# A change to a kernel

A Trainium2 kernel in raw Bass. Each change is traced through the code before it is run; then its result is given, and at the end why.

## The inputs

From the reference program:

~~~python
kernel_name = 'mk_conv_seq_d2_conv_nchw256_r2_6fe9de'
~~~

The reference program's inputs, by name, type and shape:

~~~text
x: float32 [8, 128, 32, 32]
L0_conv_norm_w: float32 [128]
L0_conv_norm_b: float32 [128]
L0_conv_wq: float32 [128, 128]
L0_conv_bq: float32 [128]
L0_conv_wk: float32 [128, 128]
L0_conv_bk: float32 [128]
L0_conv_wv: float32 [128, 128]
L0_conv_bv: float32 [128]
L0_conv_wp: float32 [128, 128]
L0_conv_bp: float32 [128]
L1_conv_w1: float32 [49, 32]
L1_conv_b1: float32 [32]
L1_conv_w2: float32 [32, 3]
L1_conv_b2: float32 [3]
L1_conv_wr: float32 [128, 128]
~~~

## The kernel

This version passes the check below. Parts that the changes do not touch are left out, as marked.

~~~python
from contextlib import ExitStack
import numpy as np
import concourse.bass as bass
from concourse import mybir
F32 = mybir.dt.float32
F32R = mybir.dt.float32r
ALU = mybir.AluOpType
ACT = mybir.ActivationFunctionType
AX = mybir.AxisListType
B, C, SIDE = 8, 128, 32
N = SIDE * SIDE
P = 128
HALF = 512
TILES = N // P
# ... lines 15 to 17 left out
TAPS = 7
NK = TAPS * TAPS
KEPS = 1e-8
NZ = 7
CH = 16 * NZ
NF = (NK + 1) // 2
UA = 2 * CH + 2 * NF
UB = 4 * NZ
UR = UA + TILES * UB
UO = CH
def ana_cols(t):
    def pair(k):
        return 2 * UA + UB * (2 * k + 1)
    own = min(t, TILES - 1 - t)
# ... lines 32 to 37 left out
UW = sum(2 * UA + UB * (2 * k + 1) for k in range(TILES // 2))
# ... lines 39 to 42 left out
K_MID, K_LO, K_ROWS = 32, 64, 96
# ... lines 44 to 50 left out
ML_P2, ML_P = 0, 1
ML_ABS, ML_BIG = 3, 5
ML_TINY, ML_RB = 6, 7
ML_S, ML_A = 8, 10
ML_SQ, ML_N2, ML_NR = 12, 14, 15
ML_M, ML_D = 16, 17
# ... lines 57 to 59 left out
ML_UV = 25
ML_LAM, ML_L2 = 27, 28
ML_E, ML_K, ML_RS = 29, 30, 31
# ... lines 63 to 68 stand in the diff
    def rounded(v):
        bits = v.view(np.uint32)
# ... lines 71 to 74 left out
def shape_tables():
# ... lines 76 to 86 left out
        for row in range(SIDE):
# ... lines 88 to 93 left out
    centre = taps[:NF]
    for t in range(TILES):
        start, _, at = ana_cols(t)
        over = start + UO - at
        own = start + UA + UB * t if t < TILES // 2 else start
        for hl in range(4):
            hh = 4 * t + hl
            for w in range(SIDE):
                row = hl * SIDE + w
# ... lines 103 to 128 left out
    gam = np.zeros((K_ROWS, GAM + NK * NK))
# ... lines 130 to 134 left out
    for row in range(CH):
# ... lines 136 to 155 left out
def attention_filter_kernel(nc, x, norm_w, norm_b, wq, bq, wk, bk, wv, bv, wp, bp, w1, b1, w2, b2,
# ... lines 157 to 159 left out
    with ExitStack() as ctx:
        def sb(name, shape, dt=F32):
            return ctx.enter_context(nc.sbuf_tensor(name, shape, dt))
# ... lines 163 to 166 left out
        def over(*groups):
            held = []
            for names in groups[:-1]:
                with ExitStack() as phase:
# ... lines 171 to 181 stand in the diff
         RTH, RTL, VTH, VTL, GH, GL, V3, KB, GF, G3C, _,
         ZH, ZL, ZF, _, KHAT, KX, _) = over(
# ... lines 184 to 215 left out
        MINUS_HALF, ONE = sb("MINUS_HALF", [P, 1]), sb("ONE", [P, 1])
        PLUS_HALF = sb("PLUS_HALF", [P, 1])
        UNUSED = sb("UNUSED", [P, 1])
        NMX, RS, RI = sb("NMX", [P, 2]), sb("RS", [P, 4]), sb("RI", [P, 4])
        W1, B1, W2 = sb("W1", [NK, HID]), sb("B1", [HID, 1]), sb("W2", [HID, 3])
        B2 = sb("B2", [NK, 3])
        C25, W1S, HIDV = sb("C25", [NF, B]), sb("W1S", [NF, HID]), sb("HIDV", [HID, B])
        ML = sb("ML", [NK, ML_END, B])
# ... lines 224 to 229 left out
        QI, KI, VI, RI_ = 0, 1, 2, 3
        def s_bank(t):
# ... lines 232 to 251 stand in the diff
        s = {n: sem(n) for n in names}
        block = ctx.enter_context(nc.Block())
# ... lines 254 to 271 left out
        def _(sp):
            sp.dma_start(MISC[:], misc).then_inc(s["d_misc"], 16)
            for i, w in ((0, wq), (1, wk), (4, wr)):
                sp.dma_start(WRAW[:, i, :], w).then_inc(s["d_w"], 16)
            sp.wait_ge(s["d_vec"], 16 * 6)
            sp.dma_start(W1[:], w1).then_inc(s["d_mlp"], 16)
            sp.dma_start(B1[:], b1.rearrange("(c a) -> c a", a=1)).then_inc(s["d_mlp"], 16)
            sp.dma_start(W2[:], w2).then_inc(s["d_mlp"], 16)
            sp.dma_start(B2[:], b2.rearrange("(a c) -> a c", a=1).broadcast_to([NK, 3]))\
                .then_inc(s["d_mlp"], 16)
            sp.dma_start(XTF[:], xt[0]).then_inc(s["d_xt"], 16)
            for b in range(1, B):
                sp.dma_start(X[:, b * N:(b + 1) * N], x_v[b]).then_inc(s["d_xs"], 16)
# ... lines 285 to 292 left out
            for h in range(2):
                half = slice(h * HALF, (h + 1) * HALF)
# ... lines 295 to 299 left out
        def _(pe):
            def mm(o, a, b_, start, stop):
                return pe.matmul(o, a, b_, start=start, stop=stop)
# ... lines 303 to 383 left out
            def out_project(p, h, nxt):
                pe.wait_ge(s["v_ol"], 2 * p + h + 1)
                if h == 0:
                    if is_later(p):
                        pe.wait_ge(s["a_ur"], p + 1)
                else:
                    pe.wait_ge(s["v_xl"], 2 * p + 1)
# ... lines 391 to 397 left out
            def x1_transposes(p, h):
# ... lines 399 to 402 left out
                ins.then_inc(s["p_xt"], 1)
            def features(t, o):
                start, width, at = ana_cols(t)
                cols = slice(start, start + width)
                for n, (a, r) in enumerate(passes(XTH[:, t, :], XTL[:, t, :],
                                                  ANH[:, cols], ANL[:, cols])):
                    ins = pe.matmul(o[:, at:at + width], a, r, start=t == FIRST and n == 0,
                                    stop=t == LAST and n == 2, skip_group_check=True)
                return ins
            def analysis(p):
                pe.wait_ge(s["v_xl"], 2 * p + 2)
                pe.wait_ge(s["d_ana"], 32)
# ... lines 415 to 417 left out
            def rt(n):
                pe.wait_ge(s["g_rst"], 2 * n + 2)
                if n > 0:
# ... lines 421 to 426 stand in the diff
                ins.then_inc(s["p_rt"], 1)
            def r3(n):
# ... lines 429 to 435 stand in the diff
                    d_ = slice((2 + c) * P, (3 + c) * P)
                    for a, r in passes(SPH[0:CH, w], SPL[0:CH, w], RTH[0:CH, d_], RTL[0:CH, d_]):
                        ins = mm(bank(5)[:, 0:P], a, r, m == 0, m == 5)
                        m += 1
                ins.then_inc(s["p_r3"], 1)
            def v3(n):
# ... lines 442 to 450 stand in the diff
                    if i >= 2:
                        if i == 2:
                            pe.wait_ge(s["v_v3l"], n + 1)
                        w = slice(2 * P + (i - 2) * CH, 2 * P + (i - 1) * CH)
# ... lines 455 to 461 stand in the diff
                    pe.wait_ge(s["a_kbh"], n + 1)
# ... lines 463 to 468 left out
            def z(b, h):
                pe.wait_ge(s["v_vtl"], b + 1)
                pe.wait_ge(s["d_far"], 16)
                if b == 0 and h == 1:
                    pe.wait_ge(s["a_ur"], B + 1)
# ... lines 474 to 485 left out
                for m, (o, a, r) in enumerate(jobs):
                    ins = mm(o, a, r, m == 0, m == len(jobs) - 1)
                ins.then_inc(s["p_z"], 1)
            def mix(b, h, last=False):
                if last:
# ... lines 491 to 502 stand in the diff
                b0, b1 = BATCHES[g]
                for b in range(b0, b1):
                    ins = mm(o[0:NF, C25_AT + b - b0:C25_AT + b - b0 + 1],
                             R[:, b * UR + UO + 2 * CH + NF:b * UR + UO + UA],
                             MISC[:, M_MEAN:M_MEAN + 1], True, True)
                ins.then_inc(s["p_c25"], 1)
            def hidden(g, o):
                b0, b1 = BATCHES[g]
                pe.wait_ge(s["v_c25"], g + 1)
                mm(o[0:HID, HID_AT:HID_AT + b1 - b0], W1S[:], C25[:, b0:b1], True, True)\
                    .then_inc(s["p_hid"], 1)
            def parameters(g, o):
                b0, b1 = BATCHES[g]
                pe.wait_ge(s["v_hid"], g + 1)
                for j in range(3):
                    at = PAR_AT + j * (b1 - b0)
                    ins = mm(o[0:NK, at:at + b1 - b0], W2[:, j:j + 1].broadcast_to([HID, NK]),
                             HIDV[:, b0:b1], True, True)
                ins.then_inc(s["p_par"], 1)
            def kernel_sum(g, o):
                b0, b1 = BATCHES[g]
                pe.wait_ge(s["a_ex"], g + 1)
                mm(o[0:NK, SUM_AT:SUM_AT + b1 - b0], MISC[0:NK, M_ONES:M_ONES + NK],
                   ML[:, ML_K, b0:b1], True, True).then_inc(s["p_sum"], 1)
            def kernel_thirds(g, o):
                b0, b1 = BATCHES[g]
                pe.wait_ge(s["v_k"], g + 1)
                for n, w in enumerate((M_SEL, M_SELT)):
                    at = K3_AT + n * (b1 - b0)
                    ins = mm(o[0:K_ROWS, at:at + b1 - b0], MISC[0:NK, w:w + K_ROWS],
                             K[:, b0:b1], True, True)
                ins.then_inc(s["p_k3"], 1)
# ... lines 535 to 557 stand in the diff
                    pe.wait_ge(s["v_wl"], 1)
                    project(0, QI, "p_q", 0)
                    project(0, KI, "p_k", N)
                for t in range(TILES):
# ... lines 562 to 570 left out
                    if prev:
                        if t == 1:
# ... lines 573 to 576 left out
                            if not nxt:
                                parameters(0, bank(MISC_BANK))
# ... lines 579 to 585 stand in the diff
                            x1_transposes(p, 0)
                        if t == 4:
                            values(p, 1, 2)
                    else:
                        if t == 3:
                            pe.wait_ge(s["d_mlp"], 16 * 4)
# ... lines 592 to 594 left out
                    if t == 4:
                        if prev:
                            pe.wait_ge(s["v_xl"], 2 * p + 1)
# ... lines 598 to 625 left out
                if not nxt:
# ... lines 627 to 700 stand in the diff
            act.dma_start(X[:, 0:N], x_v[0]).then_inc(s["d_x0"], 16)
            for i, w in ((3, wp), (2, wv)):
                act.dma_start(WRAW[:, i, :], w).then_inc(s["d_w2"], 16)
            for i, v in enumerate((norm_w, norm_b, bq, bk, bv, bp)):
                act.dma_start(VEC[:, i:i + 1], v.rearrange("(c a) -> c a", a=1))\
                    .then_inc(s["d_vec"], 16)
            act.wait_ge(s["g_one"], 2)
            act.wait_ge(s["g_zero"], 1)
            act.activation(UNUSED[:], ONE[:], ACT.Exp).then_inc(s["a_ur"], 1)
# ... lines 710 to 716 left out
            def value_hi(b, k, prev):
                act.wait_ge(s["d_xt"], 16 * b + 16)
# ... lines 719 to 724 left out
            def out_hi(p, h, pv=PV_BANK):
                act.wait_ge(s["p_pv"], 2 * p + h + 1)
                act.activation(HNH[:, h * HALF:(h + 1) * HALF], bank(pv), ACT.Identity,
                               scale=GAO[:, 0:1]).then_inc(s["a_oh"], 1)
# ... lines 729 to 751 left out
            def misc_hi(dst, done, n, out_sem):
                act.wait_ge(s[done], n)
                act.activation(dst, bank(MISC_BANK).rearrange("p (j n) -> p j n", j=4), ACT.Copy)\
                    .then_inc(s[out_sem], 1)
# ... lines 756 to 761 left out
            def g_hi(n):
                act.wait_ge(s["v_gf"], n + 1)
                if n > 0:
                    act.wait_ge(s["p_vt"], n)
                act.activation(GH[0:CH, :], GF[0:CH, :], ACT.Copy).then_inc(s["a_gh"], 1)
            def g3_copy(n):
                act.wait_ge(s["v_g3"], batch_of(n) + 1)
                if n > 0:
                    act.wait_ge(s["p_v3"], n)
                else:
                    act.wait_ge(s["g_g3z"], 1)
                act.activation(G3S.rearrange("p (s c) -> p s c", s=2)[:, :, 0:NK],
                               G3C[0:NK, n * NK:(n + 1) * NK].rearrange("p (s c) -> p s c", s=1)
                               .broadcast_to([NK, 2, NK]), ACT.Copy).then_inc(s["a_g3s"], 1)
            def khat_copy(n, h):
                act.wait_ge(s["p_kh"], 2 * n + h + 1)
                if n > 0:
                    act.wait_ge(s["g_kx"], 2 * n + h - 1)
                act.activation(KHAT[:, h * HALF:(h + 1) * HALF], bank(2 + h), ACT.Copy)\
                    .then_inc(s["a_kh2"], 1)
# ... lines 782 to 784 left out
            def z_hi(b, h):
                d_ = slice(h * HALF, (h + 1) * HALF)
                copy(ZH[:, d_], ZF[:, d_], "v_z", 2 * b + h + 1, "a_zh")
            def rt_hi(n):
                copy(RTH[0:CH, :], bank(4, HALF, CH), "p_rt", n + 1, "a_rth")
# ... lines 790 to 793 left out
            def vt_hi(n):
                copy(VTH[0:CH, :], bank(6, HALF, CH), "p_vt", n + 1, "a_vth")
            def magnitudes(g):
                b0, b1 = BATCHES[g]
# ... lines 798 to 808 stand in the diff
                b0, b1 = BATCHES[g]
                act.wait_ge(s["v_ex"], g + 1)
                act.activation(ML[:, ML_K, b0:b1], ML[:, ML_E, b0:b1], ACT.Exp, scale=-1.0)\
                    .then_inc(s["a_ex"], 1)
            def k3_hi(g, o):
                b0, b1 = BATCHES[g]
                act.wait_ge(s["p_k3"], g + 1)
                act.activation(K3[:].rearrange("p (g b) -> p g b", g=2)[:, :, b0:b1],
                               o[0:K_ROWS, K3_AT:K3_AT + 2 * (b1 - b0)]
                               .rearrange("p (g b) -> p g b", g=2), ACT.Copy)\
                    .then_inc(s["a_k3"], 1)
            def features_copy(p, bank_):
                act.wait_ge(s["p_u"], p + 1)
                act.activation(R[:, bass.ds(p * UR, UR)], bank(bank_, UR), ACT.Copy)\
                    .then_inc(s["a_ur"], 1)
# ... lines 824 to 863 left out
            def tail(p):
                et_hi(p, 7)
                out_hi(p, 0)
                k_hi(0)
# ... lines 868 to 897 stand in the diff
                if more > 1 and i != 4:
                    g3_copy(i + 2)
                if more:
# ... lines 901 to 919 stand in the diff
            TT, TS, STT = dve.tensor_tensor, dve.tensor_scalar, dve.scalar_tensor_tensor
# ... lines 921 to 938 left out
            def group_norm_c(n):
# ... lines 940 to 943 left out
                TS(GA[:], GD[:], VEC[:, 0:1], None, ALU.mult).then_inc(s["v_gn"], 1)
# ... lines 945 to 948 left out
                TS(GB[:], GS[:], -1.0, VEC[:, 1:2], ALU.mult, ALU.add).then_inc(s["v_gn"], 1)
                dve.wait_ge(s["v_gn"], 6 * n + 6)
            def bias_of(n):
                dve.wait_ge(s["p_bv"], n + 1)
                TT(BV[:, n:n + 1] if isinstance(n, int) else BV[:, bass.ds(n, 1)],
                   bank(MISC_BANK)[:, GN3_AT:GN3_AT + 1], BVP[:], ALU.add).then_inc(s["v_bv"], 1)
# ... lines 955 to 959 left out
            mb = bank(MISC_BANK)
# ... lines 961 to 1002 left out
            def et_lo(b, t):
# ... lines 1004 to 1006 left out
                for k in range(2):
                    dve.wait_ge(s["a_hi"], 2 * (TILES * b + t) + k + 1)
                    part = (slice(None), h, slice(4 * k, 4 * k + 4), slice(i * P, (i + 1) * P))
                    TT(etl[part], bank(ET_BANK + k).rearrange("p (j n) -> p j n", j=4),
                       eth[part].bitcast(F32), ALU.subtract).then_inc(s["v_lo"], 1)
            def misc_lo(lo, hi, done, n, out_sem):
                dve.wait_ge(s[done], n)
                TT(lo, bank(MISC_BANK).rearrange("p (j n) -> p j n", j=4), hi.bitcast(F32),
                   ALU.subtract).then_inc(s[out_sem], 1)
# ... lines 1016 to 1021 left out
            def residual(p, h):
                dve.wait_ge(s["p_op"], 2 * p + h + 1)
                dve.wait_ge(s["v_bv"], p + 1)
                dve.wait_ge(s["g_x1"], 2 * p + 1)
                STT(out=T[:, h * HALF:(h + 1) * HALF], in0=bank(MISC_BANK),
                    scalar=BV[:, bass.ds(p, 1)], in1=X[:, bass.ds(p * N + h * HALF, HALF)],
                    op0=ALU.add, op1=ALU.add).then_inc(s["v_x1"], 1)
            def lo(dst, full, hi, done, n, out_sem):
                dve.wait_ge(s[done], n)
                TT(dst, full, hi.bitcast(F32), ALU.subtract).then_inc(s[out_sem], 1)
            def g_full(n):
                dve.wait_ge(s["v_g1"], 2 * batch_of(n) + 2)
                if n > 0:
                    dve.wait_ge(s["v_gl"], n)
                gc = GC[:, n * 4 * NZ:(n + 1) * 4 * NZ]
                TT(GF[0:CH, :].rearrange("p (c w q) -> p c w q", c=4, w=16),
                   gc.rearrange("p (c a q) -> p c a q", c=4, a=1).broadcast_to([CH, 4, 16, NZ]),
                   MISC[0:CH, M_MASK:M_MASK + 16].rearrange("p (c w q) -> p c w q", c=1, q=1)
                   .broadcast_to([CH, 4, 16, NZ]), ALU.mult).then_inc(s["v_gf"], 1)
            def g_lo(n):
                dve.wait_ge(s["v_gf"], n + 1)
                lo(GL[0:CH, :], GF[0:CH, :], GH[0:CH, :], "a_gh", n + 1, "v_gl")
            def rt_lo(n):
                lo(RTL[0:CH, :], bank(4, HALF, CH), RTH[0:CH, :], "a_rth", n + 1, "v_rtl")
# ... lines 1046 to 1049 left out
            def z_sum(b, h):
                d_ = slice(h * HALF, (h + 1) * HALF)
                dve.wait_ge(s["p_z"], 2 * b + h + 1)
                dve.wait_ge(s["g_kx"], 2 * b + h + 1)
                if b > 0:
                    dve.wait_ge(s["g_zl"], 2 * b + h - 1)
                TT(ZF[:, d_], bank(h), KX[:, d_], ALU.add).then_inc(s["v_z"], 1)
            def z_lo_last(h):
                d_ = slice(h * HALF, (h + 1) * HALF)
                lo(ZL[:, d_], ZF[:, d_], ZH[:, d_], "a_zh", 2 * (B - 1) + h + 1, "v_zl")
# ... lines 1060 to 1066 stand in the diff
                dve.wait_ge(s["a_ur"], b1 + 1)
                TT(fr, fr, fr, ALU.mult).then_inc(s["v_m2"], 1)
                dve.wait_ge(s["v_m2"], 2 * g + 1)
                TT(fr[:, :, 0:NF], fr[:, :, 0:NF], fr[:, :, NF:2 * NF], ALU.add)\
                    .then_inc(s["v_m2"], 1)
            def centre_copy(g, o):
                b0, b1 = BATCHES[g]
                dve.wait_ge(s["p_c25"], g + 1)
                dve.tensor_copy(C25[:, b0:b1], o[0:NF, C25_AT:C25_AT + b1 - b0])\
                    .then_inc(s["v_c25"], 1)
            def hidden_relu(g, o):
                b0, b1 = BATCHES[g]
                dve.wait_ge(s["p_hid"], g + 1)
                TS(HIDV[:, b0:b1], o[0:HID, HID_AT:HID_AT + b1 - b0], B1[:, 0:1], 0.0,
                   ALU.add, ALU.max).then_inc(s["v_hid"], 1)
            ml = [0]
            def small(ins):
                ml[0] += 1
                ins.then_inc(s["v_ml"], 1)
            def settle():
                dve.wait_ge(s["v_ml"], ml[0])
            def params(g, o):
                b0, b1 = BATCHES[g]
# ... lines 1090 to 1104 stand in the diff
                if part == 1:
                    small(STT(out=m(ML_ABS, 2), in0=m(ML_P, 2), scalar=-1.0, in1=m(ML_P, 2),
                              op0=ALU.mult, op1=ALU.max))
# ... lines 1108 to 1113 left out
                    small(dve.reciprocal(m(ML_RB), m(ML_RB)))
                    settle()
# ... lines 1116 to 1135 stand in the diff
                    settle()
                    small(TT(m(ML_SC, 2), m(ML_GE, 2), wide(ML_D, 2), ALU.mult))
                    small(TT(m(ML_NN), m(ML_NN), m(ML_SQ), ALU.add))
# ... lines 1139 to 1142 left out
                    small(TT(m(ML_SC), m(ML_SC), m(ML_SGN), ALU.mult))
                    settle()
# ... lines 1145 to 1151 stand in the diff
                    small(STT(out=m(ML_UV + 1), in0=m(ML_SC), scalar=y_, in1=m(ML_UV + 1),
                              op0=ALU.mult, op1=ALU.add))
                    small(dve.reciprocal(m(ML_L2), m(ML_L2)))
# ... lines 1155 to 1159 left out
                elif part == 5:
                    small(dve.reciprocal(m(ML_LAM, 2), m(ML_LAM, 2)))
                    small(TT(m(ML_UV, 2), m(ML_UV, 2), wide(ML_RN, 2), ALU.mult))
# ... lines 1163 to 1172 stand in the diff
                small(dve.reciprocal(rs, rs))
                settle()
                TT(K[:, b0:b1], ML[:, ML_K, b0:b1], rs, ALU.mult).then_inc(s["v_k"], 1)
            def k3_lo(g, o):
                b0, b1 = BATCHES[g]
                k3 = K3[K_LO:K_ROWS, :].rearrange("p (g b) -> p g b", g=2)[:, :, b0:b1]
                lo(k3, o[K_LO:K_ROWS, K3_AT:K3_AT + 2 * (b1 - b0)]
                   .rearrange("p (g b) -> p g b", g=2), k3, "a_k3", g + 1, "v_k3")
            def g_columns(g, o):
# ... lines 1182 to 1187 stand in the diff
                                    o[0:CH, G_AT:G_AT + 4 * NZ * nb]
                                    .rearrange("p (c b) -> p c b", b=2 * nb)
                                    [:, :, k * nb:(k + 1) * nb]).then_inc(s["v_g1"], 1)
            def g3_columns(g, o):
                b0, b1 = BATCHES[g]
                nb = b1 - b0
                at = G_AT + 4 * NZ * nb
                dve.wait_ge(s["p_g3"], g + 1)
                dve.tensor_copy(G3C[0:NK, :].rearrange("p (b c) -> p c b", b=B)[:, :, b0:b1],
                                o[0:NK, at:at + NK * nb].rearrange("p (c b) -> p c b", b=nb))\
                    .then_inc(s["v_g3"], 1)
            def image(b, cur, prev, nxt):
                p = b - 1
                mb = bank(MISC_BANK)
                if not nxt:
                    magnitudes_squared(0)
                if not prev:
# ... lines 1205 to 1223 stand in the diff
                        misc_lo(XTL[:, 0:4, :], XTH[:, 0:4, :], "a_xh", 2 * p + 1, "v_xl")
                    if t == 6:
# ... lines 1226 to 1233 left out
                    if not nxt and t == 1:
                        hidden_relu(0, mb)
                    if prev and t == 1:
# ... lines 1237 to 1242 stand in the diff
                    if nxt and t == 5:
                        group_norm_b(b + 1, MISC_BANK)
# ... lines 1245 to 1275 left out
            def tail(p):
                u = bank(LAST_U_BANK)
# ... lines 1278 to 1305 stand in the diff
                if i == 1:
                    hidden_relu(1, o)
                if i == 3:
                    kernel_norm(1, o)
# ... lines 1310 to 1327 stand in the diff
                    kernel_chain(1, 4)
                if i == 3:
                    k3_lo(1, o)
                if more:
                    vt_lo(i + 1)
                if i == 1:
# ... lines 1334 to 1344 stand in the diff
            pool.memset(MINUS_HALF[:], -0.5).then_inc(s["g_one"], 1)
            pool.memset(ONE[:], 1.0).then_inc(s["g_one"], 1)
            pool.memset(PLUS_HALF[:], 0.5).then_inc(s["g_one"], 1)
            pool.memset(UNUSED[:], 0.0).then_inc(s["g_zero"], 1)
            pool.memset(GAO[:], 1.0).then_inc(s["g_x1"], 1)
            pool.wait_ge(s["g_one"], 1)
            def rstd(n):
                pool.wait_ge(s["v_gn"], 6 * n + 3)
                TT(GD[:], GS[:], MINUS_HALF[:], ALU.pow).then_inc(s["g_gn"], 1)
# ... lines 1354 to 1369 left out
            def keep_x1(p, h):
                pool.wait_ge(s["v_x1"], 2 * p + h + 1)
                pool.tensor_copy(X[:, bass.ds(p * N + h * HALF, HALF)],
                                 T[:, h * HALF:(h + 1) * HALF]).then_inc(s["g_x1"], 1)
# ... lines 1374 to 1389 left out
            def angle_root(g):
                b0, b1 = BATCHES[g]
                pool.wait_ge(s["g_one"], 3)
                pool.wait_ge(s["v_n2"], g + 1)
                TT(ML[:, ML_NR, b0:b1], ML[:, ML_N2, b0:b1],
                   PLUS_HALF[0:NK, :].broadcast_to([NK, b1 - b0]), ALU.pow)\
                    .then_inc(s["g_nr"], 1)
# ... lines 1397 to 1401 left out
            def image(b, cur, prev, nxt):
                p = b - 1
                for t in range(TILES):
# ... lines 1405 to 1415 left out
                    if prev and t == 3:
                        keep_x1(p, 0)
# ... lines 1418 to 1424 stand in the diff
                        pool.dma_start(COS[:], cos).then_inc(s["d_cos"], 16)
# ... lines 1426 to 1432 stand in the diff
                pool.memset(G3S, 0.0).then_inc(s["g_g3z"], 1)
# ... lines 1434 to 1447 stand in the diff
                if more > 2:
                    rst(i + 3)
# ... lines 1450 to 1470 left out
~~~

## The check

Each version is built for the chip and then run in the instruction-level simulator with its race detector on. The run must end, and the outputs must be finite and agree with the reference within bounds. A version can fail by a data race, a semaphore race, a deadlock, NaN or inf, wrong values, a read of memory that it has not written, or a refusal by the build. The simulator fills memory that was never written with NaN and refuses most reads of bytes that still belong to an earlier tile.

## Change 1, to the kernel above

~~~diff
--- before.py
+++ after.py
@@ -63,6 +63,7 @@
 ML_END = 32
 GAM = 2 * NZ * CH
 BATCHES = ((0, B - 2), (B - 2, B))
+SMALL = 35
 S_U = 2 * (2 * P + 2 * CH)
 S_END = S_U + 4 * HALF
 def parts(a):
@@ -171,11 +172,11 @@
                     held += [phase.enter_context(nc.sbuf_tensor(*n)) for n in names]
             return held + [sb(*n) for n in groups[-1]]
         XTF, COS = over([("XTF", [P, N], F32)], [("COS", [P, N], F32R)])
+        ANH, ANL = sb("ANH", [P, UW], F32R), sb("ANL", [P, UW], F32R)
         HNH, HNL = sb("HNH", [P, N], F32R), sb("HNL", [P, N], F32R)
         VH, VL = sb("VH", [P, TILES, P], F32R), sb("VL", [P, TILES, P], F32R)
         XTH, XTL = sb("XTH", [P, TILES, P], F32R), sb("XTL", [P, TILES, P], F32R)
         R = sb("R", [P, B * UR])
-        ANH, ANL = sb("ANH", [P, UW], F32R), sb("ANL", [P, UW], F32R)
         MISC = sb("MISC", [P, M_END])
         (E, QH, QL, KH, KL, ETH, ETL,
          SY, RST, GC, R3S, G3S, _, GAMT, _,
@@ -232,20 +233,21 @@
             return PS[:, (t % 2) * N:(t % 2 + 1) * N]
         def bank(i, n=HALF, parts=P):
             return PS[0:parts, i * HALF:i * HALF + n]
-        ET_BANK, PV_BANK, MISC_BANK = 4, 6, 7
+        ET_BANK, PV_BANK, MISC_BANK, NET_BANK = 4, 6, 7, 7
         C25_AT, HID_AT, PAR_AT, SUM_AT, K3_AT, G_AT = 0, 16, 32, 64, 96, 0
         GN1_AT, GN2_AT, GN3_AT, W1S_AT = 256, 288, 304, 320
         LAST_PV_BANK, LAST_U_BANK = 0, 1
-        MIX_BANK = (5, 7)
+        def mix_bank(b, h):
+            return bank(4 + h)
         names = """
-            d_x0 d_xs d_xt d_w d_w2 d_vec d_misc d_ana d_cos d_near d_far d_mlp d_gam d_out
+            d_x0 d_xs d_xt d_w d_w2 d_vec d_misc d_ana d_cos d_near d_far d_mlp d_gam d_gam3 d_out
             g_one g_zero p_wt v_wpt v_wt p_bvp v_bvp v_bqs a_wh v_wl p_w1s v_w1s a_root
             v_st p_gn1 p_gn2 v_gn g_gn v_t a_hh v_hl g_hl
             p_q a_qh v_ql p_k a_kh v_kl p_vf a_vh g_vl
             a_oh v_ol p_op p_bv v_bv v_gao
             p_s v_mx a_exp v_ri g_scl p_tr a_hi v_lo
             p_pv v_x1 g_x1 p_xt a_xh v_xl p_u a_ur
-            v_m2 a_mag p_c25 v_c25 p_hid v_hid p_par v_par v_ml v_n2 g_nr a_lam v_ex a_ex p_sum v_k
+            v_m2 a_mag p_c25 v_c25 p_hid v_hid p_par v_ml v_n2 g_nr a_nr a_lam v_ex a_ex p_sum v_k
             p_k3 a_k3 v_k3 g_g3z p_g1 p_g3 v_g1 v_g3
             g_rst p_rt a_rth v_rtl p_r3 a_r3 a_g3s p_v3 a_v3h v_v3l v_gf a_gh v_gl p_vt a_vth v_vtl
             a_kbh p_kh a_kh2 g_kx p_z v_z a_zh g_zl v_zl p_o v_o""".split()
@@ -421,6 +423,8 @@
                     pe.wait_ge(s["v_rtl"], n)
                 else:
                     pe.wait_ge(s["v_lo"], 2 * TILES * B)
+                if n > 1:
+                    pe.wait_ge(s["v_o"], 2 * n - 3)
                 for i, c in enumerate((1, 2, 3, 0)):
                     ins = pe.transpose(bank(4)[0:CH, i * P:(i + 1) * P],
                                        RST[:, c * CH:(c + 1) * CH], eye)
@@ -429,7 +433,7 @@
                 pe.wait_ge(s["v_rtl"], n + 1)
                 pe.wait_ge(s["d_near"], 16)
                 if n > 1:
-                    pe.wait_ge(s["v_o"], 2 * n - 3)
+                    pe.wait_ge(s["v_o"], 2 * n - 2)
                 m = 0
                 for c in range(2):
                     w = slice(c * P, (c + 1) * P)
@@ -442,9 +446,10 @@
                 pe.wait_ge(s["a_r3"], n + 1)
                 pe.wait_ge(s["a_g3s"], n + 1)
                 mm(bank(5)[:, P:2 * P], G3S, R3S, True, True).then_inc(s["p_v3"], 1)
-            def vt(n):
-                pe.wait_ge(s["v_gl"], n + 1)
-                for i in range(4):
+            def vt(n, half):
+                if half == 0:
+                    pe.wait_ge(s["v_gl"], n + 1)
+                for i in (2 * half, 2 * half + 1):
                     d_ = slice(i * P, (i + 1) * P)
                     g = slice(i * CH, (i + 1) * CH)
                     jobs = list(passes(GH[0:CH, g], GL[0:CH, g], RTH[0:CH, d_], RTL[0:CH, d_]))
@@ -455,7 +460,8 @@
                         jobs += [(SPH[:, w], V3[:]), (SPL[0:NK, w], V3[0:NK, :])]
                     for m, (a, r) in enumerate(jobs):
                         ins = mm(bank(6)[0:CH, d_], a, r, m == 0, m == len(jobs) - 1)
-                ins.then_inc(s["p_vt"], 1)
+                if half == 1:
+                    ins.then_inc(s["p_vt"], 1)
             def khat(n, h):
                 if h == 0:
                     pe.wait_ge(s["d_cos"], 16)
@@ -491,12 +497,10 @@
                     pe.wait_ge(s["v_zl"], h + 1)
                 else:
                     pe.wait_ge(s["g_zl"], 2 * b + h + 1)
-                if b > 0:
-                    pe.wait_ge(s["v_o"], 2 * b + h - 1)
                 d_ = slice(h * HALF, (h + 1) * HALF)
                 for m, (a, r) in enumerate(passes(WH[:, RI_, :], WL[:, RI_, :],
                                                   ZH[:, d_], ZL[:, d_])):
-                    ins = mm(bank(MIX_BANK[h]), a, r, m == 0, m == 2)
+                    ins = mm(mix_bank(b, h), a, r, m == 0, m == 2)
                 ins.then_inc(s["p_o"], 1)
             def centre(g, o):
                 pe.wait_ge(s["a_mag"], g + 1)
@@ -535,23 +539,28 @@
             def k3_of(g, n):
                 b0, b1 = BATCHES[g]
                 return K3[:].rearrange("p (g b) -> p g b", g=2)[:, 0:n, b0:b1]
-            def border_one(g, o):
+            def border_one(g, o, part):
                 n = 2 * (BATCHES[g][1] - BATCHES[g][0])
-                pe.wait_ge(s["v_k3"], g + 1)
-                pe.wait_ge(s["d_gam"], 16)
-                for i in range(2 * NZ):
+                if part == 0:
+                    pe.wait_ge(s["v_k3"], g + 1)
+                    pe.wait_ge(s["d_gam"], 16)
+                for i in range(NZ * part, NZ * (part + 1)):
                     ins = mm(o[0:CH, G_AT + i * n:G_AT + (i + 1) * n],
                              GAMR[:, i * CH:(i + 1) * CH], k3_of(g, 2), True, True)
-                ins.then_inc(s["p_g1"], 1)
-            def border_two(g, o):
+                if part == 1:
+                    ins.then_inc(s["p_g1"], 1)
+            def border_two(g, o, part):
                 n = BATCHES[g][1] - BATCHES[g][0]
                 at = G_AT + 4 * NZ * n
-                if g == 0:
-                    pe.wait_ge(s["v_g1"], 2)
-                for i in range(NK):
+                if part == 0:
+                    if g == 0:
+                        pe.wait_ge(s["v_g1"], 2)
+                    pe.wait_ge(s["d_gam3"], 16)
+                for i in range(NK * part // 4, NK * (part + 1) // 4):
                     ins = mm(o[0:NK, at + i * n:at + (i + 1) * n],
                              GAM3R[:, i * NK:(i + 1) * NK], k3_of(g, 1), True, True)
-                ins.then_inc(s["p_g3"], 1)
+                if part == 3:
+                    ins.then_inc(s["p_g3"], 1)
             def image(b, cur, prev, nxt):
                 p = b - 1
                 if not prev:
@@ -579,7 +588,7 @@
                         if t == 2:
                             values(p, 1, 0)
                             if not nxt:
-                                pe.wait_ge(s["v_par"], 1)
+                                pe.wait_ge(s["v_ml"], 3)
                             out_project(p, 0, nxt)
                         if t == 3:
                             values(p, 1, 1)
@@ -627,74 +636,78 @@
                     kernel_thirds(0, bank(0))
             attention(image, pe)
             def tail(p):
+                g = bank(LAST_U_BANK)
                 values(p, 0, 2)
                 transposes(p, 7)
-                border_one(0, bank(LAST_U_BANK))
+                border_one(0, g, 0)
+                border_one(0, g, 1)
                 values(p, 0, 3)
                 rt(0)
                 values(p, 1, 0, pv=LAST_PV_BANK)
+                border_two(0, g, 0)
                 out_project(p, 0, False)
                 values(p, 1, 1, pv=LAST_PV_BANK)
-                border_two(0, bank(LAST_U_BANK))
+                border_two(0, g, 1)
                 x1_transposes(p, 0)
                 values(p, 1, 2, pv=LAST_PV_BANK)
-                r3(0)
+                border_two(0, g, 2)
                 khat(0, 0)
                 values(p, 1, 3, pv=LAST_PV_BANK)
-                v3(0)
-                khat(0, 1)
+                border_two(0, g, 3)
+                r3(0)
+                out_project(p, 1, False)
                 pe.wait_ge(s["v_g3"], 1)
                 pe.wait_ge(s["v_xl"], 2 * p + 1)
                 for k in TILE_ORDER[:TILES // 2]:
-                    features(k, bank(LAST_U_BANK))
-                out_project(p, 1, False)
-                vt(0)
+                    features(k, g)
                 x1_transposes(p, 1)
-                rt(1)
-                z(0, 0)
+                v3(0)
+                khat(0, 1)
+                vt(0, 0)
+                vt(0, 1)
                 pe.wait_ge(s["v_xl"], 2 * p + 2)
                 for k in TILE_ORDER[TILES // 2:]:
-                    ins = features(k, bank(LAST_U_BANK))
+                    ins = features(k, g)
                 ins.then_inc(s["p_u"], 1)
+                rt(1)
             def step(i, more):
-                small = bank(MIX_BANK[1])
-                if i > 0:
-                    z(i, 0)
+                o = bank(NET_BANK)
+                z(i, 0)
+                if i == 4:
+                    border_one(1, o, 0)
                 if more:
                     r3(i + 1)
+                if i == 1:
+                    hidden(1, o)
+                if i == 3:
+                    kernel_sum(1, o)
                 z(i, 1)
-                if i in (1, 3, 4):
-                    pe.wait_ge(s["v_o"], 2 * i)
                 if i == 1:
-                    hidden(1, small)
-                if i == 3:
-                    kernel_sum(1, small)
+                    parameters(1, o)
                 if i == 4:
-                    border_one(1, small)
-                    border_two(1, small)
+                    border_one(1, o, 1)
                 if more:
                     v3(i + 1)
                     khat(i + 1, 0)
                     khat(i + 1, 1)
                     if i == 0:
-                        centre(1, small)
-                    if i == 1:
-                        parameters(1, small)
+                        centre(1, o)
                     if i == 3:
-                        kernel_thirds(1, small)
-                    vt(i + 1)
+                        kernel_thirds(1, o)
+                    vt(i + 1, 0)
                 mix(i, 0, last=more == 0)
+                if i == 4:
+                    border_two(1, o, 0)
+                if more:
+                    vt(i + 1, 1)
+                if i == 4:
+                    border_two(1, o, 1)
                 if more > 1:
                     rt(i + 2)
-                if i == 0:
-                    pe.wait_ge(s["v_c25"], 2)
-                if i == 1:
-                    pe.wait_ge(s["v_par"], 2)
-                if i == 3:
-                    pe.wait_ge(s["v_k3"], 2)
+                mix(i, 1, last=more == 0)
                 if i == 4:
-                    pe.wait_ge(s["v_g3"], 2)
-                mix(i, 1, last=more == 0)
+                    border_two(1, o, 2)
+                    border_two(1, o, 3)
             synthesis(tail, step)
         @block.scalar
         def _(act):
@@ -798,11 +811,17 @@
                 act.wait_ge(s["v_m2"], 2 * g + 2)
                 act.activation(FR[:, b0:b1, NF:2 * NF], FR[:, b0:b1, 0:NF], ACT.Sqrt)\
                     .then_inc(s["a_mag"], 1)
-                act.wait_ge(s["a_ur"], 1)
-                act.activation(UNUSED[:], ONE[:], ACT.Exp).then_inc(s["a_root"], 1)
+                if g == 0:
+                    act.wait_ge(s["a_ur"], 1)
+                    act.activation(UNUSED[:], ONE[:], ACT.Exp).then_inc(s["a_root"], 1)
+            def angle_root(g):
+                b0, b1 = BATCHES[g]
+                act.wait_ge(s["v_n2"], g + 1)
+                act.activation(ML[:, ML_NR, b0:b1], ML[:, ML_N2, b0:b1], ACT.Sqrt)\
+                    .then_inc(s["a_nr"], 1)
             def lam(g):
                 b0, b1 = BATCHES[g]
-                act.wait_ge(s["v_par"], g + 1)
+                act.wait_ge(s["v_ml"], SMALL * g + 3)
                 act.activation(ML[:, ML_LAM, b0:b1], ML[:, ML_P2, b0:b1], ACT.Exp)\
                     .then_inc(s["a_lam"], 1)
             def kernel_exp(g):
@@ -868,30 +887,31 @@
                 rt_hi(0)
                 g_hi(0)
                 misc_hi(XTH[:, 0:4, :], "p_xt", 2 * p + 1, "a_xh")
+                khat_copy(0, 0)
+                out_hi(p, 1, LAST_PV_BANK)
                 g3_copy(0)
                 r3_copy(0)
-                khat_copy(0, 0)
-                out_hi(p, 1, LAST_PV_BANK)
+                misc_hi(XTH[:, 4:8, :], "p_xt", 2 * p + 2, "a_xh")
                 v3_hi(0)
                 khat_copy(0, 1)
                 k_hi(1)
                 g3_copy(1)
                 vt_hi(0)
-                misc_hi(XTH[:, 4:8, :], "p_xt", 2 * p + 2, "a_xh")
+                features_copy(p, LAST_U_BANK)
+                g_hi(1)
                 rt_hi(1)
-                g_hi(1)
-                z_hi(0, 0)
-                features_copy(p, LAST_U_BANK)
-            small = bank(MIX_BANK[1])
+            o = bank(NET_BANK)
             def step(i, more):
-                if more and i > 0:
+                if more and i > 0 and i != 5:
                     g_hi(i + 1)
+                if i == 0:
+                    magnitudes(1)
                 if more:
                     r3_copy(i + 1)
-                if i > 0:
-                    z_hi(i, 0)
-                else:
-                    magnitudes(1)
+                z_hi(i, 0)
+                if i == 5:
+                    g3_copy(6)
+                    g_hi(6)
                 if more:
                     v3_hi(i + 1)
                 z_hi(i, 1)
@@ -901,19 +921,18 @@
                     khat_copy(i + 1, 0)
                     khat_copy(i + 1, 1)
                 if i == 3:
-                    k3_hi(1, small)
+                    k3_hi(1, o)
                 if more > 1:
                     k_hi(i + 2)
-                if i == 4:
-                    g3_copy(6)
                 if more:
                     vt_hi(i + 1)
-                if more > 1:
-                    rt_hi(i + 2)
                 if i == 1:
+                    angle_root(1)
                     lam(1)
                 if i == 2:
                     kernel_exp(1)
+                if more > 1:
+                    rt_hi(i + 2)
             synthesis(tail, step)
         @block.vector
         def _(dve):
@@ -1060,7 +1079,7 @@
             def result(b, h):
                 dve.wait_ge(s["p_o"], 2 * b + h + 1)
                 xs = X[:, bass.ds(b * N + h * HALF, HALF)]
-                TT(xs, bank(MIX_BANK[h]), xs, ALU.add).then_inc(s["v_o"], 1)
+                TT(xs, mix_bank(b, h), xs, ALU.add).then_inc(s["v_o"], 1)
             def magnitudes_squared(g):
                 b0, b1 = BATCHES[g]
                 fr = FR[:, b0:b1, :]
@@ -1090,15 +1109,18 @@
                 dve.wait_ge(s["p_par"], g + 1)
                 for j, row in enumerate((ML_P, ML_P + 1, ML_P2)):
                     at = PAR_AT + j * (b1 - b0)
-                    small(TS(ML[:, row, b0:b1], o[0:NK, at:at + b1 - b0], B2[:, j:j + 1],
-                             None, ALU.add))
+                    to = ML[:, row, b0:b1]
+                    small(TS(to, o[0:NK, at:at + b1 - b0], B2[:, j:j + 1], None, ALU.add))
                 settle()
-                TS(ML[:, ML_P2, b0:b1], ML[:, ML_P2, b0:b1], 1.0, None, ALU.mult)\
-                    .then_inc(s["v_par"], 1)
+            def rows(g, i, n):
+                b0, b1 = BATCHES[g]
+                return ML[:, i:i + n, b0:b1]
             def kernel_chain(g, part):
                 b0, b1 = BATCHES[g]
                 def m(i, n=1):
-                    return ML[:, i:i + n, b0:b1]
+                    return rows(g, i, n)
+                def own(i):
+                    return ML[:, i:i + 1, b0:b1]
                 def wide(i, n):
                     return m(i).broadcast_to([NK, n, b1 - b0])
                 x_, y_ = MISC[0:NK, M_XY:M_XY + 1], MISC[0:NK, M_XY + 1:M_XY + 2]
@@ -1116,20 +1138,20 @@
                     small(TT(m(ML_S, 4), m(ML_P, 4), wide(ML_RB, 4), ALU.mult))
                     settle()
                 elif part == 2:
-                    p1 = ML[:, ML_S + 1:ML_S + 4:2, b0:b1]
+                    p1 = m(ML_S + 1, 3)[:, 0:3:2, :]
                     small(TT(p1, p1, wide(ML_TINY, 2), ALU.add))
                     settle()
                     small(TT(m(ML_SQ, 2), m(ML_S, 2), m(ML_S, 2), ALU.mult))
                     settle()
-                    TT(m(ML_N2), m(ML_SQ), m(ML_SQ + 1), ALU.add).then_inc(s["v_n2"], 1)
+                    TT(own(ML_N2), m(ML_SQ), m(ML_SQ + 1), ALU.add).then_inc(s["v_n2"], 1)
                     small(TS(m(ML_GE), m(ML_S + 1), 0.0, None, ALU.is_lt))
                     small(TS(m(ML_GE + 1), m(ML_S + 1), 0.0, None, ALU.is_ge))
                     small(TS(m(ML_SGN), m(ML_S), 0.0, None, ALU.is_ge))
                     settle()
                     small(TS(m(ML_SGN), m(ML_SGN), 2.0, -1.0, ALU.mult, ALU.add))
                 elif part == 3:
-                    dve.wait_ge(s["g_nr"], g + 1)
-                    small(TT(m(ML_M), m(ML_A + 1), m(ML_NR), ALU.add))
+                    dve.wait_ge(s["a_nr" if g else "g_nr"], 1)
+                    small(TT(m(ML_M), m(ML_A + 1), own(ML_NR), ALU.add))
                     settle()
                     small(TT(m(ML_D), m(ML_M), m(ML_A), ALU.subtract))
                     small(TT(m(ML_NN), m(ML_M), m(ML_M), ALU.mult))
@@ -1145,7 +1167,7 @@
                 elif part == 4:
                     small(TS(m(ML_UV, 2), m(ML_SC, 2), x_, None, ALU.mult))
                     dve.wait_ge(s["a_lam"], g + 1)
-                    small(TS(m(ML_L2), m(ML_LAM), KEPS, None, ALU.add))
+                    small(TS(m(ML_L2), own(ML_LAM), KEPS, None, ALU.add))
                     settle()
                     small(STT(out=m(ML_UV), in0=m(ML_SC + 1), scalar=y_, in1=m(ML_UV),
                               op0=ALU.mult, op1=ALU.subtract))
@@ -1163,10 +1185,10 @@
                     settle()
                     small(TT(m(ML_UV, 2), m(ML_UV, 2), m(ML_LAM, 2), ALU.mult))
                     settle()
-                    TT(m(ML_E), m(ML_UV), m(ML_UV + 1), ALU.add).then_inc(s["v_ex"], 1)
+                    TT(own(ML_E), m(ML_UV), m(ML_UV + 1), ALU.add).then_inc(s["v_ex"], 1)
             def kernel_norm(g, o):
                 b0, b1 = BATCHES[g]
-                rs = ML[:, ML_RS, b0:b1]
+                rs = rows(g, ML_RS, 1)[:, 0, :]
                 dve.wait_ge(s["p_sum"], g + 1)
                 small(TS(rs, o[0:NK, SUM_AT:SUM_AT + b1 - b0], KEPS, None, ALU.add))
                 settle()
@@ -1182,6 +1204,8 @@
                 b0, b1 = BATCHES[g]
                 nb = b1 - b0
                 dve.wait_ge(s["p_g1"], g + 1)
+                if g == 1:
+                    dve.wait_ge(s["p_g3"], 2)
                 for k in range(2):
                     dve.tensor_copy(GC.rearrange("p (b c) -> p c b", b=B)
                                     [:, k * 2 * NZ:(k + 1) * 2 * NZ, b0:b1],
@@ -1205,19 +1229,6 @@
                     project_lo(QL, QH, 0, BQS[:, 0:1], "a_qh", "v_ql", b)
                     project_lo(KL, KH, N, VEC[:, 3:4], "a_kh", "v_kl", b)
                 for t in range(TILES):
-                    if not nxt:
-                        if t == 2:
-                            params(0, mb)
-                        if t == 3:
-                            kernel_chain(0, 1)
-                        if t == 4:
-                            kernel_chain(0, 2)
-                        if t == 5:
-                            kernel_chain(0, 3)
-                        if t == 6:
-                            kernel_chain(0, 4)
-                        if t == 7:
-                            kernel_chain(0, 5)
                     if prev and t == 3:
                         residual(p, 0)
                     if prev and t == 4:
@@ -1237,6 +1248,18 @@
                         et_lo(p, 7)
                     if t >= 2:
                         et_lo(b, t - 2)
+                    if not nxt:
+                        if t == 2:
+                            params(0, mb)
+                            kernel_chain(0, 1)
+                        if t == 3:
+                            kernel_chain(0, 2)
+                        if t == 5:
+                            kernel_chain(0, 3)
+                        if t == 6:
+                            kernel_chain(0, 4)
+                        if t == 7:
+                            kernel_chain(0, 5)
                     if nxt and t == 2:
                         dve.wait_ge(s["d_xs"], 16 * (B - 1))
                         stats(b + 1)
@@ -1278,28 +1301,30 @@
                 et_lo(p, 7)
                 g_columns(0, u)
                 out_lo(p, 0)
+                rt_lo(0)
                 g_full(0)
-                rt_lo(0)
                 residual(p, 0)
                 g_lo(0)
-                g3_columns(0, u)
                 misc_lo(XTL[:, 0:4, :], XTH[:, 0:4, :], "a_xh", 2 * p + 1, "v_xl")
                 g_full(1)
                 out_lo(p, 1, LAST_PV_BANK)
+                g3_columns(0, u)
+                residual(p, 1)
+                misc_lo(XTL[:, 4:8, :], XTH[:, 4:8, :], "a_xh", 2 * p + 2, "v_xl")
                 v3_lo(0)
-                residual(p, 1)
                 vt_lo(0)
-                misc_lo(XTL[:, 4:8, :], XTH[:, 4:8, :], "a_xh", 2 * p + 2, "v_xl")
+                magnitudes_squared(1)
+                g_lo(1)
                 rt_lo(1)
-                g_lo(1)
-                z_sum(0, 0)
-                magnitudes_squared(1)
-            o = bank(MIX_BANK[1])
+            o = bank(NET_BANK)
             def step(i, more):
-                if i > 0:
-                    z_sum(i, 0)
-                    if more:
-                        g_lo(i + 1)
+                z_sum(i, 0)
+                if i == 5:
+                    g_columns(1, o)
+                    g_full(6)
+                    g3_columns(1, o)
+                if more and i > 0:
+                    g_lo(i + 1)
                 if i == 2:
                     kernel_chain(1, 3)
                 z_sum(i, 1)
@@ -1310,18 +1335,15 @@
                 if not more:
                     z_lo_last(0)
                     z_lo_last(1)
-                if i == 4:
-                    dve.wait_ge(s["p_g3"], 2)
-                    g_columns(1, o)
-                    g3_columns(1, o)
                 if more:
                     v3_lo(i + 1)
                 if i == 1:
                     params(1, o)
-                if more > 1:
+                if more > 1 and i != 4:
                     g_full(i + 2)
                 if i == 0:
                     centre_copy(1, o)
+                result(i, 0)
                 if i == 1:
                     kernel_chain(1, 1)
                 if i == 2:
@@ -1334,11 +1356,11 @@
                     kernel_chain(1, 2)
                 if i == 2:
                     kernel_chain(1, 5)
-                result(i, 0)
                 if more > 1:
                     rt_lo(i + 2)
                 result(i, 1)
             synthesis(tail, step)
+            assert ml[0] == 2 * SMALL
         @block.gpsimd
         def _(pool):
             TT = pool.tensor_tensor
@@ -1418,7 +1440,7 @@
                     if not prev and t == 7:
                         pool.dma_start(ANH[:], anah).then_inc(s["d_ana"], 16)
                         pool.dma_start(ANL[:], anal).then_inc(s["d_ana"], 16)
-                    if not nxt and t == 4:
+                    if not nxt and t == 3:
                         angle_root(0)
                     if not nxt and t == 6:
                         pool.wait_ge(s["g_vl"], 2 * B)
@@ -1426,7 +1448,9 @@
             attention(image, pool)
             def tail(p):
                 pool.wait_ge(s["p_s"], TILES * B)
-                pool.dma_start(GAMT[0:K_ROWS, 0:GAM + NK * NK], gam).then_inc(s["d_gam"], 16)
+                pool.dma_start(GAMT[0:K_ROWS, 0:GAM], gam[:, 0:GAM]).then_inc(s["d_gam"], 16)
+                pool.dma_start(GAMT[0:K_ROWS, GAM:GAM + NK * NK], gam[:, GAM:GAM + NK * NK])\
+                    .then_inc(s["d_gam3"], 16)
                 rst(0)
                 pool.dma_start(SY[:, 0:S_U], syn[:, 0:S_U]).then_inc(s["d_near"], 16)
                 pool.dma_start(SY[:, S_U:S_END], syn[:, S_U:S_END]).then_inc(s["d_far"], 16)
@@ -1434,14 +1458,12 @@
                 keep_x1(p, 0)
                 rst(1)
                 k_x1(0, 0)
+                keep_x1(p, 1)
                 k_x1(0, 1)
-                keep_x1(p, 1)
                 rst(2)
             def step(i, more):
                 if more:
                     z_lo(i, 0)
-                    if i == 2:
-                        angle_root(1)
                     z_lo(i, 1)
                     k_x1(i + 1, 0)
                     k_x1(i + 1, 1)
~~~

### Trace

1. Hunks in order.
   - Constants: `SMALL = 35`.
   - `ANH, ANL` are allocated earlier at the same size.
   - `NET_BANK` is 7, and `mix_bank(b, h)` is bank 4+h where it was banks 5 and 7.
   - Semaphores: `d_gam3` and `a_nr` come in, `v_par` goes.
   - `rt` waits `v_o >= 2n-3`, and `r3` waits `2n-2`.
   - `vt` is split in halves.
   - `mix` loses its `v_o` wait.
   - `border_one` and `border_two` are split in parts.
   - PE image waits `v_ml >= 3`.
   - PE tail and step are reordered.
   - ACT: `a_root` only for g=0, a new `angle_root`, `lam` on `v_ml`, reordered tail and step.
   - DVE: `result`, `params`, `rows`/`own`, chain parts, `g_columns` waits `p_g3`, image/tail/step order, the assert.
   - Pool: `angle_root(0)` moves to t=3, the gam DMA is split, `keep_x1(p, 1)` precedes `k_x1(0, 1)`, and `angle_root(1)` goes.

2. Allocation and names. The two ANH/ANL tiles only trade places with HNH through R, so the total is unchanged. Semaphores grow by one net; the list holds well under the 256 that the Trainium skill's overview gives. `v_par` is gone from every printed use: PE, `lam` and `params`. This closes.

3. Bank 4, `rt` against `mix`. Could `rt(n)` overwrite a mix result not yet read?
   - Step i has `mix(i, 0)`, `vt(i+1, 1)`, `rt(i+2)`. `rt(i+2)` waits `v_o >= 2i+1`, exactly `result(i,0)`.
   - For i=0, `rt(2)` waits 1; for i=5, `rt(7)` waits 11.
   - The other way, `mix(i,0)` needs `rt_hi` and `rt_lo` of i+1 done. `r3(i+1)` earlier in the step waits `v_rtl >= i+2`, and `rt_lo` itself follows `a_rth`. Closed for i=0..6.

4. Bank 5, `r3`/`v3` against `mix(i,1)`.
   - `r3(i+1)` waits `v_o >= 2i`, which is `result(i-1,1)`.
   - `v3(i+1)` writes bank 5 only after `a_r3`.
   - `vt(i+1, 1)` reaches `wait_ge(s["v_v3l"], i+2)` before `mix(i,1)`, so `v3_hi` and `v3_lo` have left the bank.

5. Step 7 has no `r3` or `rt`. What orders `mix(7,0)` behind `result(6,0)`, now that the `v_o` wait is removed?
   - `mix(7,0)` waits `v_zl >= 1`, from `z_lo_last(0)`.
   - DVE issues `result(6,0)` and `result(6,1)` in step 6, and `z_lo_last` in step 7. The Trainium skill's PSUM page calls the VectorE queue strict FIFO. Reads of bank 4 or 5 are therefore over when `v_zl` rises.
   - The VectorE page warns that its DRAIN gives no data visibility for a same-engine read-after-write. Here the hazard is a completed read before another engine's write, so the warning does not bite.
   - `mix(7,1)` closes likewise with `v_zl >= 2`.

6. Bank 7 as network bank.
   - The last tail use is `x1_transposes(p,1)`, read by `misc_hi` and `misc_lo`. PE waits `v_xl >= 2p+2` before the second features.
   - `centre(1)` in step 0 is read by `centre_copy`; `hidden` waits `v_c25 >= 2`, `parameters` waits `v_hid >= 2`, `kernel_sum` waits `a_ex >= 2` (after `params` on DVE), `kernel_thirds` waits `v_k >= 2`, and `border_one(1)` waits `v_k3 >= 2`.
   - `border_two(1)` does not wait `v_g1`, but `g_columns(1)` now waits `p_g3 >= 2`, so no DVE read overlaps the writes.
   - Columns: n=4 gives 14*4=56; border two starts at 28*2=56 and ends at 56+98=154. For group 0 it is 168, then 168+294=462. Both fit 512.

7. `vt` halves and RTH. `rt_hi(n)` waits only `p_rt`, so could it overwrite RTH while `vt(n-1)` reads? In the step, `vt(i+1, 1)` precedes `rt(i+2)` on PE; in the tail, `vt(0, 1)` precedes `rt(1)`. The skill states that matmuls complete in program order, so `p_rt` implies that vt is over. Half 1 holds i=2 and its V3 wait. Bank 6 of the previous batch was released by `v_vtl >= i+1` in `z(i,0)`.

8. ZH is rewritten by `z_hi(i,0)` while `mix(i-1,·)` may read it. `z_sum` waits `p_z`, and `z(i,0)` follows `mix(i-1,1)` on PE, so the chain p_z, v_z, z_hi covers it. `z(0,1)` on bank 1 still waits `a_ur >= B+1`, past `features_copy`.

9. Tail order, searched for a cycle.
   - PE: border_one, rt(0), border_two part 0 (`v_g1 >= 2`; DVE runs `g_columns` before `out_lo`), out_project, values, khat(0,0), part 3, r3(0), out_project(p,1), features, x1_transposes, v3(0).
   - ACT: khat_copy, out_hi(p,1), g3_copy, r3_copy, misc_hi, v3_hi. Each producer sits earlier on PE, except those of g3_copy: `g3_columns` on DVE and the memset of G3S on Pool.
   - DVE: `out_lo`, `g3_columns`, `residual`, `misc_lo`, `v3_lo`, `vt_lo`, then `magnitudes_squared(1)` on `a_ur`. ACT issues `features_copy` before `g_hi(1)` and needs nothing of DVE after `vt_lo` for it. No cycle.
   - Pool `keep_x1(p,1)` waits only the residual.

10. Steps 4 and 5. `g_full(6)` and `g3_copy(6)` leave step 4.
    - Step 5 DVE: z_sum(5,0), g_columns (v_g1=4), g_full(6) on `v_g1 >= 4` and `v_gl >= 6`, g3_columns, g_lo(6).
    - ACT: r3_copy(6), z_hi(5,0), g3_copy(6) (`v_g3 >= 2`, `p_v3 >= 6`), g_hi(6), v3_hi(6).
    - PE: z(5,0), r3(6), z(5,1), v3(6) on `a_g3s >= 7`. It meets.
    - g_full(7) later in step 5 waits `v_gl >= 7`, already issued.

11. Kernel chain, group 1.
    - DVE `kernel_chain(1, 2)` raises v_n2 to 2 in step 1, after `vt_lo(2)`. ACT waits for it after `vt_hi(2)` and before `rt_hi(3)`; DVE's `rt_lo(3)` comes later. No cycle.
    - `kernel_chain(1, 3)` in step 2 waits `a_nr >= 1`; that Sqrt is the only incrementer. ML_NR is written before it is read.
    - `kernel_exp(1)` waits v_ex, which DVE gives before `rt_lo(4)`.
    - ScalarE Sqrt and Exp on SBUF are legal; `p1` still names rows 9 and 11.

12. `v_ml` as a cross-engine semaphore. Only DVE raises it, in queue order. The third `small` writes ML_P2, so `v_ml >= 3` gives PE the end of the three bank reads and `lam(0)` its row. For g=1, 38 needs exactly 35 per group. Part of the chain is left out, so the 35 cannot be summed; `assert ml[0] == 2 * SMALL` guards it, and both groups trace the same code.

13. Image, t=2. DVE now does `et_lo(b, 0)` before `params`, while PE blocks on `v_ml >= 3`. If the transposes of tile 0 came after that wait, this would hang. The tail does `transposes(p, 7)` after the loop over eight tiles, a lag that puts tile 0 near t=2. The deciding lines are left out. `residual(p,0)` is at t=3, after out_project. Pool's `angle_root(0)` at t=3 waits on `kernel_chain(0, 2)`, also at t=3; part 3 waits at t=5.

14. DMA split. `d_gam` covers `[:, 0:GAM]` and `d_gam3` the rest, each with its own count of 16. `border_one` waits the first and `border_two` the second, through the views GAMR and GAM3R, whose definitions are left out. `a_root` loses an increment; no printed line waits on it.

15. Weighing. No printed line yields a fault. The riskiest access is the write of `mix(7,h)` into banks 4 and 5 without a `v_o` wait, closed by `pe.wait_ge(s["v_zl"], h + 1)` behind the results in the DVE queue. What remains open is the count 35 and the t=2 order. The forecast is that it passes.

Verdict before the run: it passes the check (chance of passing: 80 in 100).

### Result

The version passed the check. It also gave the right result on a Trainium2 chip.

## Why change 1 passed

A near version deadlocked:

~~~text
DeadlockException: Deadlock detected!
simulate(): machine quiescent with 43 timeline(s) still parked — deadlock:
  core 0 I-1732: parked on SemWait { wait: SyncWait { sync_type: semaphore, id: 204, ant_name: Some("v_gl"), wait_mode: sem_ge_imm, wait_value: Some(8), wait_reg: None }, receive_overhead_ns: 29 }
  core 0 I-1751: parked on DeviceAcqui
~~~

From that version to this one:

~~~diff
--- before.py
+++ after.py
@@ -903,5 +903,5 @@
             o = bank(NET_BANK)
             def step(i, more):
-                if more and 0 < i < 5:
+                if more and i > 0 and i != 5:
                     g_hi(i + 1)
                 if i == 0:
@@ -918,6 +918,4 @@
                 if more > 1 and i != 4:
                     g3_copy(i + 2)
-                if i == 6:
-                    g_hi(7)
                 if more:
                     khat_copy(i + 1, 0)
~~~

The order that the near version broke is that of `g_hi` on ACT against `g_lo` on DVE. In steps 1 to 6 DVE issues `g_lo(i + 1)` between `z_sum(i, 0)` and `z_sum(i, 1)`. `g_lo(7)` waits `a_gh` >= 8, which `g_hi(7)` supplies. ACT must therefore issue `g_hi(7)` before `z_hi(6, 1)`, which waits `v_z` >= 14 from `z_sum(6, 1)`.

The passing line `if more and i > 0 and i != 5:` puts `g_hi(7)` first in step 6. Its waits are met there: `v_gf` >= 8 from `g_full(7)` and `p_vt` >= 7 from `vt(6, 1)`, both issued in step 5. Step 5 is the exception: `g_hi(6)` follows `z_hi(5, 0)` but still precedes `z_hi(5, 1)`.

The near version had `0 < i < 5` and put `g_hi(7)` under `if i == 6:` after `z_hi(i, 1)`. ACT then waits for `z_sum(6, 1)`, DVE stands before it in `g_lo(7)`, and `g_lo(7)` waits for ACT. The message's `v_gl` wait of 8 is likely `vt(7, 0)` on PE, a victim, since `g_lo(7)` would give that increment. The deciding rule comes from the code, with the Trainium skill's strict FIFO for ScalarE and VectorE: a wait must not stand ahead of the instruction its producer needs.

The trace in hindsight. The forecast was right. Step 10 came nearest: it lists ACT and DVE in step 5, with `g_hi(6)` and `g_lo(6)` in their places, and says that the step meets, but it never sets `g_hi(7)` against `z_hi(6, 1)` in step 6, where the near version hung. Steps 9 and 11 found no cycle in the tail and in the group 1 chain, and the run agrees. Step 13 guessed a lag that left-out lines decide, and step 12 could not sum the 35; the build and run settle both, as the assert held and nothing hung. Step 14 left the GAMR and GAM3R views open; the correct values settle them for this run.

To carry over. When a producer call is moved within one in-order queue, as `g_hi` was, check each special-cased trip: the call must precede every wait on that queue whose own producer stands behind the consumer on the other engine.
